# Completion signalling between PE, ACT and DVE for the mixed single-slot units of the pipelined expert stage

A Trainium2 kernel in raw Bass, reviewed for correctness before it was run.

## The reference

~~~python
import numpy as np
import jax
import jax.numpy as jnp
def _softmax(x, axis=-1):
    return jax.nn.softmax(x, axis=axis)
def _gelu(x):
    return jax.nn.gelu(x, approximate=True)
def _silu(x):
    return jax.nn.silu(x)
def _sigmoid(x):
    return jax.nn.sigmoid(x)
def _layernorm(x, axis=-1, eps=1e-05):
    m = jnp.mean(x, axis=axis, keepdims=True)
    v = jnp.var(x, axis=axis, keepdims=True)
    return (x - m) / jnp.sqrt(v + eps)
def _scatter_add(tgt, idx, src, axis=0):
    return tgt.at[idx].add(src)
def _segment_sum(src, seg, n):
    return jax.ops.segment_sum(src, seg, n)
kernel_name = 'mk_seq_preln_d1_jaxref_r4_1a1d56'
def setup_inputs(seed: int=0):
    np.random.seed(seed)
    _w = jnp.asarray
    def _L0_attn_setup():
        import jax, jax.numpy as jnp
        import numpy as np
        D_MODEL = 512
        D_INNER = 1024
        D_STATE = 16
        DT_RANK = 128
        D_CONV = 4
        EPS = 1e-05
        def _rmsnorm(x, w):
            return x * jax.lax.rsqrt(jnp.mean(jnp.square(x), axis=-1, keepdims=True) + EPS) * w
        def _depthwise_causal_conv(x, conv_w, conv_b):
            k = conv_w[:, None, :]
            y = jax.lax.conv_general_dilated(x, k, window_strides=(1,), padding=((D_CONV - 1, 0),), dimension_numbers=('NWC', 'WIO', 'NWC'), feature_group_count=D_INNER)
            return y + conv_b
        def _selective_scan(u, delta, A, B, C, D):
            deltaA = jnp.exp(jnp.einsum('bld,dn->bldn', delta, A))
            deltaBu = jnp.einsum('bld,bln,bld->bldn', delta, B, u)
            dA = jnp.moveaxis(deltaA, 1, 0)
            dBu = jnp.moveaxis(deltaBu, 1, 0)
            Ct = jnp.moveaxis(C, 1, 0)
            b, l, d = u.shape
            n = A.shape[1]
            def step(h, inputs):
                dA_t, dBu_t, C_t = inputs
                h = h * dA_t + dBu_t
                y = jnp.einsum('bdn,bn->bd', h, C_t)
                return (h, y)
            h0 = jnp.zeros((b, d, n), u.dtype)
            _, ys = jax.lax.scan(step, h0, (dA, dBu, Ct))
            y = jnp.moveaxis(ys, 0, 1)
            return y + u * D
        key = jax.random.key(seed)
        ks = jax.random.split(key, 10)
        b, l = (1, 256)
        s = 0.02
        x = jax.random.normal(ks[0], (b, l, D_MODEL), jnp.float32)
        w_norm = jnp.ones((D_MODEL,), jnp.float32)
        W_in = jax.random.normal(ks[1], (D_MODEL, 2 * D_INNER), jnp.float32) * s
        conv_w = jax.random.normal(ks[2], (D_CONV, D_INNER), jnp.float32) * 0.3
        conv_b = jnp.zeros((D_INNER,), jnp.float32)
        W_xp = jax.random.normal(ks[3], (D_INNER, DT_RANK + 2 * D_STATE), jnp.float32) * s
        W_dt = jax.random.normal(ks[4], (DT_RANK, D_INNER), jnp.float32) * s
        b_dt = jnp.full((D_INNER,), -4.0, jnp.float32)
        A_log = jnp.log(jnp.tile(jnp.arange(1, D_STATE + 1, dtype=jnp.float32), (D_INNER, 1)))
        D = jnp.ones((D_INNER,), jnp.float32)
        W_out = jax.random.normal(ks[5], (D_INNER, D_MODEL), jnp.float32) * s
        return dict(x=x, w_norm=w_norm, W_in=W_in, conv_w=conv_w, conv_b=conv_b, W_xp=W_xp, W_dt=W_dt, b_dt=b_dt, A_log=A_log, D=D, W_out=W_out)
    _L0_attn_in = _L0_attn_setup()
    def _L0_ffn_setup():
        import jax, jax.numpy as jnp
        import numpy as np
        from jax import lax
        H = 512
        I = 256
        E = 32
        K = 4
        SH_I = 512
        EPS = 1e-06
        def _rmsnorm(x, w, eps=EPS):
            var = jnp.mean(jnp.square(x.astype(jnp.float32)), axis=-1, keepdims=True)
            return (x * lax.rsqrt(var + eps)).astype(x.dtype) * w
        key = jax.random.key(seed)
        ks = jax.random.split(key, 8)
        s = lambda d: 1.0 / np.sqrt(d)
        return {'x': jax.random.normal(ks[0], (2, 512, H), jnp.float32), 'norm_w': jnp.ones((H,), jnp.float32), 'router_w': jax.random.normal(ks[1], (E, H), jnp.float32) * s(H), 'w1': jax.random.normal(ks[2], (E, H, 2 * I), jnp.float32) * s(H), 'w2': jax.random.normal(ks[3], (E, I, H), jnp.float32) * s(I), 'sg': jax.random.normal(ks[4], (H, SH_I), jnp.float32) * s(H), 'su': jax.random.normal(ks[5], (H, SH_I), jnp.float32) * s(H), 'sd': jax.random.normal(ks[6], (SH_I, H), jnp.float32) * s(SH_I)}
    _L0_ffn_in = _L0_ffn_setup()
    _d = {'L0_attn_x': _L0_attn_in['x'], 'L0_attn_w_norm': _L0_attn_in['w_norm'], 'L0_attn_W_in': _L0_attn_in['W_in'], 'L0_attn_conv_w': _L0_attn_in['conv_w'], 'L0_attn_conv_b': _L0_attn_in['conv_b'], 'L0_attn_W_xp': _L0_attn_in['W_xp'], 'L0_attn_W_dt': _L0_attn_in['W_dt'], 'L0_attn_b_dt': _L0_attn_in['b_dt'], 'L0_attn_A_log': _L0_attn_in['A_log'], 'L0_attn_D': _L0_attn_in['D'], 'L0_attn_W_out': _L0_attn_in['W_out'], 'L0_ffn_norm_w': _L0_ffn_in['norm_w'], 'L0_ffn_router_w': _L0_ffn_in['router_w'], 'L0_ffn_w1': _L0_ffn_in['w1'], 'L0_ffn_w2': _L0_ffn_in['w2'], 'L0_ffn_sg': _L0_ffn_in['sg'], 'L0_ffn_su': _L0_ffn_in['su'], 'L0_ffn_sd': _L0_ffn_in['sd']}
    _x0 = _d['L0_attn_x']
    _d['L0_attn_x'] = jax.random.normal(jax.random.fold_in(jax.random.key(seed), 1), (2, 1024, 512), dtype=_x0.dtype)
    del _x0
    return _d
def reference(L0_attn_x, L0_attn_w_norm, L0_attn_W_in, L0_attn_conv_w, L0_attn_conv_b, L0_attn_W_xp, L0_attn_W_dt, L0_attn_b_dt, L0_attn_A_log, L0_attn_D, L0_attn_W_out, L0_ffn_norm_w, L0_ffn_router_w, L0_ffn_w1, L0_ffn_w2, L0_ffn_sg, L0_ffn_su, L0_ffn_sd):
    def _L0_attn_ref(x, w_norm, W_in, conv_w, conv_b, W_xp, W_dt, b_dt, A_log, D, W_out):
        import jax, jax.numpy as jnp
        import numpy as np
        D_MODEL = 512
        D_INNER = 1024
        D_STATE = 16
        DT_RANK = 128
        D_CONV = 4
        EPS = 1e-05
        def _rmsnorm(x, w):
            return x * jax.lax.rsqrt(jnp.mean(jnp.square(x), axis=-1, keepdims=True) + EPS) * w
        def _depthwise_causal_conv(x, conv_w, conv_b):
            k = conv_w[:, None, :]
            y = jax.lax.conv_general_dilated(x, k, window_strides=(1,), padding=((D_CONV - 1, 0),), dimension_numbers=('NWC', 'WIO', 'NWC'), feature_group_count=D_INNER)
            return y + conv_b
        def _selective_scan(u, delta, A, B, C, D):
            deltaA = jnp.exp(jnp.einsum('bld,dn->bldn', delta, A))
            deltaBu = jnp.einsum('bld,bln,bld->bldn', delta, B, u)
            dA = jnp.moveaxis(deltaA, 1, 0)
            dBu = jnp.moveaxis(deltaBu, 1, 0)
            Ct = jnp.moveaxis(C, 1, 0)
            b, l, d = u.shape
            n = A.shape[1]
            def step(h, inputs):
                dA_t, dBu_t, C_t = inputs
                h = h * dA_t + dBu_t
                y = jnp.einsum('bdn,bn->bd', h, C_t)
                return (h, y)
            h0 = jnp.zeros((b, d, n), u.dtype)
            _, ys = jax.lax.scan(step, h0, (dA, dBu, Ct))
            y = jnp.moveaxis(ys, 0, 1)
            return y + u * D
        xn = _rmsnorm(x, w_norm)
        xz = xn @ W_in
        xs, res = jnp.split(xz, 2, axis=-1)
        xs = _depthwise_causal_conv(xs, conv_w, conv_b)
        xs = jax.nn.silu(xs)
        A = -jnp.exp(A_log)
        xdbc = xs @ W_xp
        dt_r = xdbc[..., :DT_RANK]
        B = xdbc[..., DT_RANK:DT_RANK + D_STATE]
        C = xdbc[..., DT_RANK + D_STATE:]
        delta = jax.nn.softplus(dt_r @ W_dt + b_dt)
        y = _selective_scan(xs, delta, A, B, C, D)
        y = y * jax.nn.silu(res)
        out = y @ W_out + x
        return out
    def _L0_ffn_ref(x, norm_w, router_w, w1, w2, sg, su, sd):
        import jax, jax.numpy as jnp
        import numpy as np
        from jax import lax
        H = 512
        I = 256
        E = 32
        K = 4
        SH_I = 512
        EPS = 1e-06
        def _rmsnorm(x, w, eps=EPS):
            var = jnp.mean(jnp.square(x.astype(jnp.float32)), axis=-1, keepdims=True)
            return (x * lax.rsqrt(var + eps)).astype(x.dtype) * w
        B, S, _ = x.shape
        residual = x
        h = _rmsnorm(x, norm_w)
        flat = h.reshape(-1, H)
        T = flat.shape[0]
        logits = flat.astype(jnp.float32) @ router_w.T
        scores = jax.nn.softmax(logits, axis=-1)
        topk_w, topk_ids = lax.top_k(scores, K)
        topk_w = topk_w / jnp.sum(topk_w, axis=-1, keepdims=True)
        ids = topk_ids.reshape(-1)
        sort_idx = jnp.argsort(ids)
        tok_idx = sort_idx // K
        xs = jnp.take(flat, tok_idx, axis=0)
        group_sizes = jnp.bincount(ids, length=E).astype(jnp.int32)
        gu = lax.ragged_dot(xs, w1, group_sizes)
        g, u = jnp.split(gu, 2, axis=-1)
        act = jax.nn.silu(g) * u
        ys = lax.ragged_dot(act, w2, group_sizes)
        y = jnp.zeros((T * K, H), ys.dtype).at[sort_idx].set(ys)
        routed = jnp.sum(y.reshape(T, K, H) * topk_w[..., None].astype(ys.dtype), axis=1)
        shared = jax.nn.silu(flat @ sg) * (flat @ su) @ sd
        out = residual + (routed + shared).reshape(B, S, H)
        return out
    x = L0_attn_x
    x = x + _L0_attn_ref(_layernorm(x, axis=-1), L0_attn_w_norm, L0_attn_W_in, L0_attn_conv_w, L0_attn_conv_b, L0_attn_W_xp, L0_attn_W_dt, L0_attn_b_dt, L0_attn_A_log, L0_attn_D, L0_attn_W_out)
    x = x + _L0_ffn_ref(_layernorm(x, axis=-1), L0_ffn_norm_w, L0_ffn_router_w, L0_ffn_w1, L0_ffn_w2, L0_ffn_sg, L0_ffn_su, L0_ffn_sd)
    return x
_drawn_inputs = setup_inputs
def setup_inputs(seed=0):
    import zlib
    import numpy as np
    out = dict(_drawn_inputs(seed))
    spreads = {'L0_attn_w_norm': (1.0, 0.2),
     'L0_attn_conv_b': (0.0, 0.1),
     'L0_attn_b_dt': (-4.0, 0.2),
     'L0_attn_D': (1.0, 0.2),
     'L0_ffn_norm_w': (1.0, 0.2)}
    factors = {}
    for name, (base, spread) in spreads.items():
        noise = np.random.default_rng([zlib.crc32(name.encode()), seed]).standard_normal(out[name].shape)
        drawn = base * np.exp(spread * noise) if base else spread * noise
        out[name] = jnp.asarray(drawn.astype(out[name].dtype))
    for name, factor in factors.items():
        out[name] = (out[name] * factor).astype(out[name].dtype)
    return out
~~~

## The kernel before

This version failed with a semaphore race:

~~~text
SemaphoreRace: PE (I-13601) increments semaphore 231:e_up_done from 2 to 3 and is not ordered after DVE (I-10582)'s wait for it >= 2, which can be met by PE (I-13574) (incremented it to 2) and also by this update: on hardware the wait may pass after either.
~~~

Parts that the change does not touch are left out, as marked.

~~~python
from contextlib import ExitStack
import numpy as np
import concourse.bass as bass
from concourse import mybir
ALU = mybir.AluOpType
ACT = mybir.ActivationFunctionType
AX = mybir.AxisListType
F32 = mybir.dt.float32
F16 = mybir.dt.float16
I32 = mybir.dt.int32
U32 = mybir.dt.uint32
P = 128
NB, LEN, DM = 2, 1024, 512
T = NB * LEN
TT = T // P
DI, NS, DR, KW = 1024, 16, 128, 4
KC = DM // P
DC = DI // P
SEG = 512
HALVES = LEN // SEG
NSEG = NB * HALVES
ST = SEG // P
Q = 4
NQ = NS // Q
E, FI, TOPK = 32, 256, 4
ROW = DM + E
FC = FI // P
SH = 512
RING = 4
PIECE = 32
GROUPS, PART, QUARTER = E // RING, P // 2, P // 4
SHARED, SLOTS = 5, 2 * RING + 1
MAIN = SHARED * SLOTS + (GROUPS - SHARED) * 2 * RING
SPARE = 5
REST = (T - 2 * P - PART) * TOPK // P + 2
NT = MAIN + REST
FREE_FROM = 18048
AHEAD = 6
EARLY = 4
EPS_LN, EPS_RMS_A, EPS_RMS_F = 1e-5, 1e-5, 1e-6
EXP_TABLES = "natural_log_exp_and_others"
# ... lines 42 to 49 left out
class Memory:
    def __init__(self, nc, offset):
        self.nc, self.free, self.home = nc, offset, {}
    def size(self, shape, dt):
        n = 2 if dt == F16 else 4
        for extent in shape[1:]:
            n *= extent
# ... lines 57 to 64 left out
def constants(nc, c, ctx, dram):
    sb = lambda name, shape, dt=F32: ctx.enter_context(nc.sbuf_tensor(name, shape, dt))
    c.ident, c.ones, c.tri = sb("ident", [P, P]), sb("ones", [P, P]), sb("tri", [P, P])
    c.made = ctx.enter_context(nc.semaphore("const_made"))
def front(nc, c, dram):
    ctx = ExitStack()
    with ctx:
        def sem(name):
            return ctx.enter_context(nc.semaphore(name))
        bank = [ctx.enter_context(nc.psum_tensor(f"bank{i}", [P, SEG], F32)) for i in range(8)]
# ... lines 75 to 106 left out
        HC, UNITS = SH // P, TT // ST * (SH // P)
# ... lines 108 to 115 left out
        fr_scale, fr_bias = new("fr_scale", [P, NSEG, ST]), new("fr_bias", [P, NSEG, ST])
        c.w1r, c.w2r = over("w1_ring", "c_rep", [P, RING, KC, 2 * FI]), over("w2_ring", "w_out", [P, RING, FC, DM])
        c.xg = over("xg", "xa", [P, AHEAD, ROW])
        c.xT = over("xT", "b_rep", [P, 2, KC, 2 * P])
        def turned(eng, n, u, v):
            for rows in range(0, P, PIECE):
                for cols in range(0, P, PIECE):
                    x = c.xg[rows:rows + PIECE, n % AHEAD, 0:DM].rearrange("p (k m) -> p k m", k=KC)[:, :, cols:cols + PIECE]
                    ins = eng.transpose(c.xT[cols:cols + PIECE, u % 2, :, v * P + rows:v * P + rows + PIECE], x)
            return ins
        c.turned = turned
# ... lines 127 to 155 left out
        NM = (T - 2 * P) // PART
# ... lines 157 to 167 left out
        HOT = 4
# ... lines 169 to 174 left out
        PLACED, RESTED, LISTED = E, 2 * E, 2 * E + 2 * REST
        names = ("const_ready small_loaded aneg_ready diag_ready xp_loaded out_loaded stat_done mv_ready ln_chain "
                 "rvar_ready ms_ready rrms_ready scales_ready pool_chain xn_ready tap_done "
                 "conv_chain xs_ready bcd_written sp_chain sp_ready delta_ready "
                 "du_made du_ready bq_made b3_made da_ready scan_done state_saved weighed cmul_done y_summed gate_done "
                 "xr_ready").split()
        S = {n: sem("m_" + n) for n in names}
# ... lines 182 to 192 left out
        f_names = ("blank_made blank_stored shared_loaded stat mv_ready ln_chain rvar_ready ms_ready rrms_ready pool_chain "
                   "scales_ready flat_ready base_made gate_done up_done silu_done act_ready "
                   "iota_made chain max_ready exp_done mask_ready weights_ready counted tables_ready tables_turned places_known hot_ready "
                   "placed listed upper_listed flat_scaled lt_done").split()
        F = {n: sem("f_" + n) for n in f_names}
# ... lines 198 to 203 left out
        NSM = 16 * len(small)
        LAST = NSEG * DC - 1
# ... lines 206 to 209 left out
        def by_pool(g, q):
            if leaving(g):
                return (0, 0)
            if q == NQ - 1:
                return (0, Q)
            return (Q // 2, Q) if q == NQ - 2 and dense(g) else (0, 0)
        def by_vector(g, q):
            a, b = by_pool(g, q)
            return (0, Q) if a == b else (0, a)
        v_count, p_count, nv, np_ = {}, {}, 0, 0
        for g in range(LAST + 1):
# ... lines 221 to 257 left out
        SINGLE = 2
# ... lines 259 to 268 left out
        def share_of(half):
            return range(half * DC // 2, (half + 1) * DC // 2) if half < SINGLE else range(half - SINGLE, half - SINGLE + 1)
        HALVED = ("out", "dtr", "bc")
        UNBANKED = ("lt", "gate", "up", "rt")
        def closing_items():
# ... lines 274 to 281 left out
            for u in range(1, UNITS):
                items += [gate(u)] + ([lt(3)] if u == 1 else []) + [up(u)]
                items += [rt(routing[u])] if u in routing else []
                items += [dn(i) for i in range(u - HC, u)] if u % HC == 0 else []
            items += [dn(i) for i in range(UNITS - HC, UNITS)]
            return items
        closing = closing_items()
        where, uses, held, turn = {}, [0] * 8, None, 0
        for it in opening + [it for g in range(LAST + 1) for gap in gap_items(g) for it in gap] + closing:
# ... lines 291 to 298 left out
            if it[0] in HALVED and it[3] == 1:
                held = None
                continue
            turn = 1 - turn if held is None else 1 - held
            where[key] = (turn, uses[turn])
            uses[turn] += 1
# ... lines 305 to 316 left out
        def gap_of(g, gap, kind, half=0):
            return [it for it in gap_items(g)[gap] if it[0] == kind and it[3] == half] if 0 <= g <= LAST else []
        xa_order = [("turn", 1, i) for i in range(ST)]
        for s in range(2, NSEG):
            xa_order += [("stat", s, i) for i in range(ST)] + [("turn", s, i) for i in range(ST)]
        xa_at = {k: (n % 2, n // 2 + 1) for n, k in enumerate(xa_order)}
        with nc.Block(no_gpsimd_drain=True) as block:
            @block.sync
            def _(eng):
# ... lines 326 to 343 left out
                def load_xa(kind, s, i):
# ... lines 345 to 347 left out
                    if n >= 2:
                        old, so, io = xa_order[n - 2]
                        if old == "stat":
                            eng.wait_ge(S["stat_done"], so * ST + io + 1)
                        else:
                            filled(eng, "turn", so, io)
                    eng.dma_start(xa[:, n % 2], dram.x[s * ST + i]).then_inc(xa_loaded[n % 2], 16)
# ... lines 355 to 468 left out
                def load_expert(e):
                    at = eng.value_load(c.expert_at[0:1, e:e + 1], min_val=0, max_val=E - 1)
                    ds = bass.ds(at, 1)
                    eng.dma_start(c.w1r[:, e], dram.w1[ds].rearrange("a p k n -> (a p) k n")).then_inc(c.w_landed[e], 16)
                    eng.dma_start(c.w2r[:, e], dram.w2[ds].rearrange("a p k n -> (a p) k n")).then_inc(c.w_landed[e], 16)
                def store_base(i):
# ... lines 475 to 506 left out
            def _(eng):
# ... lines 508 to 522 left out
                def normed(s, i):
# ... lines 524 to 526 left out
                    if s == 0:
                        x = h[:, 0, i, :]
                    else:
                        u, n = xa_at["turn", s, i]
                        x = xa[:, u]
# ... lines 532 to 558 left out
                def silu_z(g):
                    ps, taken = filled(eng, "z", g // DC, g)
                    after(eng, S["gate_done"], g - 1)
                    eng.activation(zs[:, g % 2], ps[:], ACT.Silu).then_inc(taken, 1)
                def dtr_out(s):
# ... lines 564 to 579 left out
                def spread_du(g):
                    eng.wait_ge(S["du_made"], g + 1)
                    if g:
                        eng.wait_ge(S["bq_made"], v_count[g - 1, NQ - 1])
                    else:
                        was_free(eng, 4)
                    eng.activation(du_ps[:], du[:], ACT.Copy).then_inc(S["du_ready"], 1)
# ... lines 587 to 700 left out
                def silu_gate(i):
                    eng.wait_ge(F["gate_done"], i + 1)
                    after(eng, F["act_ready"], i - 1)
                    eng.activation(gs[:, i % 2], gu_ps[i % 2][0][:], ACT.Silu).then_inc(F["silu_done"], 1)
# ... lines 705 to 740 left out
            def _(eng):
                def statistics(s, tiles):
                    if s >= NSEG:
                        return
                    for i in tiles:
                        if s < 2:
                            eng.wait_ge(x_loaded[s][i], 16)
                            x = h[:, s, i, :]
                        else:
                            u, n = xa_at["stat", s, i]
                            eng.wait_ge(xa_loaded[u], 16 * n)
# ... lines 752 to 762 left out
                def conv(s, j):
# ... lines 764 to 767 left out
                    for sft in range(1, KW):
                        if s % 2 == 0:
                            k = KW - sft
                            old = conv_b[:, j:j + 1].to_broadcast([P, KW - 1]) if sft == 1 else tail[:, j, 0:k]
                            link(eng.scalar_tensor_tensor(tail[:, j, 0:k], p[:, SEG - k:SEG], w[:, j, sft - 1:sft], old,
                                                          ALU.mult, ALU.add))
# ... lines 774 to 798 left out
                def scans(g, q):
                    s, d = divmod(g, DC)
                    spread_done(eng, g, q)
                    for j in range(Q):
                        eng.wait_ge(S["da_ready"], (g * NQ + q) * Q + j + 1)
                        col = d * NS + q * Q + j
                        init = 0.0 if s % 2 == 0 else state[:, col:col + 1]
                        eng.tensor_tensor_scan(h[:, q, j, :], da[j][:], h[:, q, j, :], init, ALU.mult, ALU.add)\
                            .then_inc(S["scan_done"], 1)
                def gate(g):
# ... lines 809 to 813 left out
                    read(eng, "z", s, g)
                    eng.tensor_tensor(x, y_ps[:], zs[:, g % 2], ALU.mult).then_inc(S["gate_done"], 1)
                statistics(0, range(ST))
                eng.wait_ge(S["small_loaded"], NSM)
# ... lines 818 to 846 left out
                def flat_stat(t):
                    g, i = divmod(t, ST)
                    if g < NSEG - 1:
                        eng.wait_ge(f_loaded[g], 16)
                    else:
                        read(eng, "out", g, i)
                    eng.bn_stats(f_st6[:, g, i, :], c.base[:, t, :]).then_inc(F["stat"], 1)
# ... lines 854 to 867 left out
                def mult(i):
                    eng.wait_ge(F["silu_done"], i + 1)
                    eng.wait_ge(F["up_done"], i + 1)
                    if i >= HC:
                        filled(eng, "dn", 0, i // HC * HC - 1)
# ... lines 873 to 1241 left out
            def _(eng):
# ... lines 1243 to 1247 left out
                def run(it):
# ... lines 1249 to 1254 left out
                    if kind == "turn":
                        eng.wait_ge(S["xn_ready"], s * ST + i + 1)
                        x = h[:, 0, i, :] if s == 0 else xa[:, xa_at["turn", s, i][0]]
                        for k in range(KC):
                            ins = eng.transpose(out[:, k * P:(k + 1) * P], x[:, k * P:(k + 1) * P], c.ident[:])
# ... lines 1260 to 1284 left out
                    elif kind == "out":
                        eng.wait_ge(S["out_loaded"], 16)
                        eng.wait_ge(S["gate_done"], s * DC + (half + 1) * (DC // 2))
                        for d in range(half * DC // 2, (half + 1) * DC // 2):
                            eng.matmul(out[:], xs[:, s % 2, d, i * P:(i + 1) * P], w_out[:, d, :], start=(d == 0), stop=False)
# ... lines 1290 to 1322 left out
                    elif kind in ("gate", "up"):
# ... lines 1324 to 1327 left out
                        after(eng, F["act_ready"], i - 1)
                        w, to, made = {"gate": (w_g, gu_ps[i % 2][0], "gate_done"), "up": (w_u, gu_ps[i % 2][1], "up_done")}[kind]
                        for k in range(KC):
                            ins = eng.matmul(to[:], w[:, k, f * P:(f + 1) * P], flT[:, group * ST:(group + 1) * ST, k, :],
# ... lines 1332 to 1357 left out
                def summed(g, q):
# ... lines 1359 to 1361 left out
                    if q == 0:
                        after(eng, S["gate_done"], g)
                        eng.wait_ge(S["diag_ready"], 1)
                        eng.wait_ge(S["xs_ready"], g + 1)
                        eng.matmul(y_ps[:], d_diag[:, d, :], xs[:, s % 2, d, :], start=True, stop=False)
                    eng.wait_ge(S["cmul_done"], g * NQ + q + 1)
                    for j in range(Q // 2 if folded(g, q) else Q):
                        ins = eng.matmul(y_ps[:], c.ident[:], h[:, q, j, :], start=False, stop=(q == NQ - 1 and j == Q - 1))
                    ins.then_inc(S["y_summed"], 1)
# ... lines 1371 to 1380 left out
def experts(nc, c, dram):
    ctx = ExitStack()
    with ctx:
        KEPT = 8
        g_ps = [ctx.enter_context(nc.psum_tensor(f"g_ps{i}", [P, 512], F32)) for i in range(2)]
        u_ps = [ctx.enter_context(nc.psum_tensor(f"u_ps{i}", [P, 512], F32)) for i in range(2)]
        y_ps = [ctx.enter_context(nc.psum_tensor(f"y_ps{i}", [P, 512], F32)) for i in range(2)]
        gathered, xg, xT = c.gathered, c.xg, c.xT
        mem = Memory(nc, c.late)
        sb = mem.new
# ... lines 1391 to 1393 left out
        which, into_upper, sent = sb("which", [P, 1], I32), sb("into_upper", [P, 1], I32), sb("sent", [P, 1])
        names = "xT_ready gate_done up_done silu_done act_ready aT_done aT_ready y_done y_ready share_ready".split()
        S = {n: ctx.enter_context(nc.semaphore("e_" + n)) for n in names}
        r_names = ("which_ready gathered xT_ready w_landed h_done act_ready aT_done aT_ready y_done share_ready "
                   "y_ready added sent").split()
        R = {n: ctx.enter_context(nc.semaphore("r_" + n)) for n in r_names}
        added = [ctx.enter_context(nc.semaphore(f"e_added{v}")) for v in range(2)]
        MIXED, JOINT = RING, SHARED * SLOTS
# ... lines 1402 to 1405 left out
        def places(n):
# ... lines 1407 to 1409 left out
            if k == MIXED:
                return [m * RING + 1, m * RING + 2, m * RING + 3]
            return [m * RING + (k if k < MIXED else k - 1) // 2]
        def last_slot(place):
            m, v = divmod(place, RING)
            return m * SLOTS + (1, MIXED, 6, 8)[v] if m < SHARED else JOINT + 2 * (place - SHARED * RING) + 1
        def shares(n):
            return n + 1 + 2 * min(SHARED, (n + SLOTS - MIXED) // SLOTS)
# ... lines 1418 to 1423 left out
        NU = SHARED * (RING + 1) + E - SHARED * RING
        def single(u):
            return len(slots_of(u)) == 1
        def singles(u):
            return sum(single(v) for v in range(u + 1))
        def last_of(u):
            return slots_of(u)[-1]
        def batch_size(b):
            return 3 if b < SHARED * RING and b % RING else 2
        def batch_of(n):
            return places(n)[-1]
# ... lines 1435 to 1449 left out
        with nc.Block(no_gpsimd_drain=True) as block:
            @block.sync
            def _(eng):
                for place in range(RING, E):
                    u = place % RING
                    at = eng.value_load(c.expert_at[0:1, place:place + 1], min_val=0, max_val=E - 1)
                    ds = bass.ds(at, 1)
                    eng.wait_ge(S["y_done"], last_slot(place - RING) + 1)
                    eng.dma_start(c.w1r[:, u], dram.w1[ds].rearrange("a p k n -> (a p) k n")).then_inc(c.w_landed[u], 16)
                    eng.dma_start(c.w2r[:, u], dram.w2[ds].rearrange("a p k n -> (a p) k n")).then_inc(c.w_landed[u], 16)
                def one_more(r):
                    eng.wait_ge(S["y_done"], MAIN)
                    eng.wait_ge(R["y_done"], r + 1)
                    for v in range(2):
                        ds = bass.ds(eng.value_load(c.rest_at[0:1, bass.ds(r * 2 + v, 1)], min_val=0, max_val=E - 1), 1)
                        eng.dma_start(c.w1r[:, v], dram.w1[ds].rearrange("a p k n -> (a p) k n")).then_inc(R["w_landed"], 16)
                        eng.dma_start(c.w2r[:, v], dram.w2[ds].rearrange("a p k n -> (a p) k n")).then_inc(R["w_landed"], 16)
                rest(eng, one_more)
            @block.gpsimd
            def _(eng):
                eng.sem_inc(R["sent"], 1)
                def gather(n):
                    after(eng, S["xT_ready"], n - AHEAD - 1)
                    if n >= AHEAD:
                        eng.wait_ge(S["share_ready"], shares(n - AHEAD))
                    eng.indirect_dma_start(out=xg[:, n % AHEAD, :], out_offset=None, in_=dram.flat,
                                           in_offset=bass.IndirectOffsetOnAxis(ap=c.slot_token[:, n:n + 1], axis=0))\
                        .then_inc(gathered[n % AHEAD], 16)
                def scatter(n, b):
                    eng.wait_ge(S["y_ready"], n + 1)
                    landed(eng, b - 1)
                    eng.indirect_dma_start(out=dram.out_rows,
                                           out_offset=bass.IndirectOffsetOnAxis(ap=c.slot_token[:, n:n + 1], axis=0),
                                           in_=y[:, n % KEPT, :], in_offset=None, compute_op=ALU.add).then_inc(added[b % 2], 16)
                def scatter_piece(n, v, b):
                    eng.wait_ge(S["y_ready"], n + 1)
                    landed(eng, b - 1)
                    part = pieces[v]
                    at = (c.slot_token, c.slot_upper, c.slot_last)[v][0:part.stop - part.start, n:n + 1]
                    eng.indirect_dma_start(out=dram.out_rows, out_offset=bass.IndirectOffsetOnAxis(ap=at, axis=0),
                                           in_=y[part, n % KEPT, :], in_offset=None, compute_op=ALU.add)\
                        .then_inc(added[b % 2], 16)
                for n in range(EARLY, AHEAD):
                    gather(n)
                eng.wait_ge(c.base_stored, 16 * TT)
                def turn(n):
                    if n >= 1 and n - 1 + AHEAD < MAIN:
                        gather(n - 1 + AHEAD)
                for m in range(SHARED):
                    first, b = m * SLOTS, m * RING
                    for n in (first, first + 1):
                        turn(n)
                        scatter(n, b)
                    for n in (first + 2, first + 3):
                        turn(n)
                        scatter(n, b + 1)
                    turn(first + MIXED)
                    scatter_piece(first + MIXED, 0, b + 1)
                    scatter_piece(first + MIXED, 1, b + 2)
                    for n in (first + 5, first + 6):
                        turn(n)
                        scatter(n, b + 2)
                    scatter_piece(first + MIXED, 2, b + 3)
                    for n in (first + 7, first + 8):
                        turn(n)
                        scatter(n, b + 3)
                for n in range(JOINT, MAIN):
                    turn(n)
                    scatter(n, places(n)[0])
                def passed(r, step):
                    eng.wait_ge(R["sent"], r * 4 + (1 + step))
                    eng.tensor_tensor(sent[:], c.ones[:, 0:1], c.ones[:, 0:1], ALU.mult).then_inc(R["sent"], 1)
                def one_more(r):
                    all_landed(eng)
                    eng.wait_ge(R["which_ready"], r * 2 + 2)
                    eng.wait_ge(S["xT_ready"], MAIN - 2)
                    eng.wait_ge(S["share_ready"], shares(MAIN - 1))
                    passed(r, 0)
                    eng.indirect_dma_start(out=xg[:, 0, :], out_offset=None, in_=dram.flat,
                                           in_offset=bass.IndirectOffsetOnAxis(ap=which[:, 0:1], axis=0)).then_inc(R["gathered"], 16)
                    eng.wait_ge(R["y_ready"], r + 1)
                    for v in range(2):
                        at = (which, into_upper)[v][0:PART, 0:1]
                        passed(r, 1 + v)
                        eng.indirect_dma_start(out=dram.out_rows, out_offset=bass.IndirectOffsetOnAxis(ap=at, axis=0),
                                               in_=y[halves[v], 0, :], in_offset=None, compute_op=ALU.add).then_inc(R["added"], 16)
                        eng.wait_ge(R["added"], r * 32 + 16 * (v + 1))
                    passed(r, 3)
                rest(eng, one_more)
                all_landed(eng)
            @block.scalar
            def _(eng):
                def silu_gate(u):
                    eng.wait_ge(S["gate_done"], u + 1)
                    if u >= 2:
                        eng.wait_ge(S["y_done"], last_of(u - 2) + 1)
                        if single(u - 2):
                            eng.wait_ge(S["aT_done"], singles(u - 2))
                    width = FI if single(u) else FC * 2 * P
                    eng.activation(act[:, u % 2, 0:width], g_ps[u % 2][:, 0:width], ACT.Silu).then_inc(S["silu_done"], 1)
                def act_turned(u):
                    eng.wait_ge(S["aT_done"], singles(u))
                    eng.activation(aT[:], u_ps[u % 2][:, 0:FI].rearrange("p (k t) -> p k t", k=FC), ACT.Copy)\
                        .then_inc(S["aT_ready"], 1)
                silu_gate(0)
                for u in range(NU):
                    if u + 1 < NU:
                        silu_gate(u + 1)
                    if single(u):
                        act_turned(u)
                def one_more(r):
                    eng.wait_ge(R["h_done"], r + 1)
                    eng.activation(act[:, 0, 0:FI], g_ps[0][:, 0:FI], ACT.Silu).then_inc(R["act_ready"], 1)
                    eng.wait_ge(R["aT_done"], r + 1)
                    eng.activation(aT[:], u_ps[0][:, 0:FI].rearrange("p (k t) -> p k t", k=FC), ACT.Copy)\
                        .then_inc(R["aT_ready"], 1)
                rest(eng, one_more)
            @block.vector
            def _(eng):
                def rows_turned(u):
                    after(eng, S["up_done"], u - 1)
                    for v, n in enumerate(slots_of(u)):
                        eng.wait_ge(gathered[n % AHEAD], 16 * (n // AHEAD + 1))
                        c.turned(eng, n, u, v).then_inc(S["xT_ready"], 1)
                def mult(u):
                    eng.wait_ge(S["silu_done"], u + 1)
                    eng.wait_ge(S["up_done"], u + 1)
                    a = act[:, u % 2]
                    if single(u):
                        ins = eng.tensor_tensor(a[:, 0:FI], a[:, 0:FI], g_ps[u % 2][:, FI:2 * FI], ALU.mult)
                    else:
                        ins = eng.tensor_tensor(a, a, u_ps[u % 2][:], ALU.mult)
                    ins.then_inc(S["act_ready"], 1)
                def shares_of(n):
                    u = n % AHEAD
                    eng.wait_ge(gathered[u], 16 * (n // AHEAD + 1))
                    rows = pieces if mixed(n) else (slice(0, P),)
                    for place, part in zip(places(n), rows):
                        at = eng.value_load(c.share_at[0:1, place:place + 1], min_val=1, max_val=E)
                        eng.tensor_scalar(share[part, u:u + 1], xg[part, u, bass.ds(at + (DM - 1), 1)], 0.0, None, ALU.add)\
                            .then_inc(S["share_ready"], 1)
                def weighted(n):
                    eng.wait_ge(S["y_done"], n + 1)
                    eng.wait_ge(S["share_ready"], shares(n))
                    if n >= KEPT:
                        landed(eng, batch_of(n - KEPT))
                    eng.tensor_scalar(y[:, n % KEPT, :], y_ps[n % 2][:], share[:, n % AHEAD:n % AHEAD + 1], None, ALU.mult)\
                        .then_inc(S["y_ready"], 1)
                rows_turned(1)
                mult(0)
                for u in range(NU):
                    if u + 2 < NU:
                        rows_turned(u + 2)
                    for n in slots_of(u - 1) if u else ():
                        shares_of(n)
                        weighted(n)
                    if u + 1 < NU:
                        mult(u + 1)
                for n in slots_of(NU - 1):
                    shares_of(n)
                    weighted(n)
                def one_more(r):
                    all_landed(eng)
                    eng.wait_ge(R["sent"], r * 4 + 1)
                    eng.tensor_scalar(which[:], c.slot_token[:, bass.ds(r + MAIN, 1)], 0.0, None, ALU.add).then_inc(R["which_ready"], 1)
                    eng.tensor_scalar(into_upper[0:PART, :], c.slot_upper[0:PART, bass.ds(r + MAIN, 1)], 0.0, None, ALU.add)\
                        .then_inc(R["which_ready"], 1)
                    eng.wait_ge(R["gathered"], r * 16 + 16)
                    eng.wait_ge(S["up_done"], NU)
                    c.turned(eng, 0, 0, 0).then_inc(R["xT_ready"], 1)
                    eng.wait_ge(R["act_ready"], r * 2 + 1)
                    eng.tensor_tensor(act[:, 0, 0:FI], act[:, 0, 0:FI], g_ps[0][:, FI:2 * FI], ALU.mult).then_inc(R["act_ready"], 1)
                    for v in range(2):
                        at = eng.value_load(c.rest_share[0:1, bass.ds(r * 2 + v, 1)], min_val=1, max_val=E)
                        eng.tensor_scalar(share[halves[v], 0:1], xg[halves[v], 0, bass.ds(at + (DM - 1), 1)], 0.0, None, ALU.add)\
                            .then_inc(R["share_ready"], 1)
                    eng.wait_ge(R["share_ready"], r * 2 + 2)
                    eng.wait_ge(R["y_done"], r + 2)
                    eng.tensor_scalar(y[:, 0, :], y_ps[0][:], share[:, 0:1], None, ALU.mult).then_inc(R["y_ready"], 1)
                rest(eng, one_more)
            @block.tensor
            def _(eng):
                eng.sem_inc(R["y_done"], 1)
                def both(out, turned, ring, k, n_k):
                    for v in range(2):
                        ins = eng.matmul(out[halves[v], :], turned[:, k, halves[v]], ring[:, v, k, :], start=(k == 0), stop=(k == n_k - 1))
                    return ins
                def each(out, turned, ring, k, n_k):
                    for v, owner in enumerate((1, 1, 2, 3)):
                        part = slice(v * QUARTER, (v + 1) * QUARTER)
                        ins = eng.matmul(out[part, :], turned[:, k, part], ring[:, owner, k, :], start=(k == 0), stop=(k == n_k - 1))
                    return ins
                def ready_for(u):
                    for place in places(slots_of(u)[0]):
                        eng.wait_ge(c.w_landed[place % RING], 32 * (place // RING + 1))
                    after(eng, S["xT_ready"], last_of(u) - 1)
                    after(eng, S["act_ready"], u - 1)
                def inner(u, out, first):
                    own = places(slots_of(u)[0])[0] % RING
                    for f in range(FC):
                        for k in range(KC):
                            ins = eng.matmul(out[:, f * 2 * P:(f + 1) * 2 * P], c.w1r[:, own, k, first + f * P:first + (f + 1) * P],
                                             xT[:, u % 2, k, :], start=(k == 0), stop=(k == KC - 1))
                    return ins
                def gate(u):
                    ready_for(u)
                    i = u % 2
                    if single(u):
                        for k in range(KC // 2):
                            each(g_ps[i], xT[:, i], c.w1r, k, KC)
                    else:
                        inner(u, g_ps[i], 0).then_inc(S["gate_done"], 1)
                def up(u):
                    i = u % 2
                    if single(u):
                        for k in range(KC // 2, KC):
                            ins = each(g_ps[i], xT[:, i], c.w1r, k, KC)
                        ins.then_inc(S["gate_done"], 1)
                        eng.sem_inc(S["up_done"], 1)
                    else:
                        inner(u, u_ps[i], FI).then_inc(S["up_done"], 1)
                def turn_act(u):
                    eng.wait_ge(S["act_ready"], u + 1)
                    for k in range(FC):
                        ins = eng.transpose(u_ps[u % 2][:, k * P:(k + 1) * P], act[:, u % 2, k * P:(k + 1) * P], c.ident[:])
                    ins.then_inc(S["aT_done"], 1)
                def down(u):
                    if single(u):
                        eng.wait_ge(S["aT_ready"], singles(u))
                    else:
                        eng.wait_ge(S["act_ready"], u + 1)
                    turned = act[:, u % 2].rearrange("p (f t) -> p f t", f=FC)
                    for v, n in enumerate(slots_of(u)):
                        i = n % 2
                        after(eng, S["y_ready"], n - 1)
                        for k in range(FC):
                            if single(u):
                                ins = each(y_ps[i], aT, c.w2r, k, FC)
                            else:
                                ins = eng.matmul(y_ps[i][:], turned[:, k, v * P:(v + 1) * P], c.w2r[:, places(n)[0] % RING, k, :],
                                                 start=(k == 0), stop=(k == FC - 1))
                        ins.then_inc(S["y_done"], 1)
                gate(0)
                up(0)
                for u in range(NU):
                    if u + 1 < NU:
                        gate(u + 1)
                    if single(u):
                        turn_act(u)
                    if u + 1 < NU:
                        up(u + 1)
                    down(u)
                def one_more(r):
                    eng.wait_ge(R["xT_ready"], r + 1)
                    eng.wait_ge(R["w_landed"], r * 64 + 64)
                    eng.wait_ge(S["act_ready"], NU)
                    for k in range(KC):
                        ins = both(g_ps[0], xT[:, 0], c.w1r, k, KC)
                    ins.then_inc(R["h_done"], 1)
                    eng.wait_ge(R["act_ready"], r * 2 + 2)
                    for k in range(FC):
                        ins = eng.transpose(u_ps[0][:, k * P:(k + 1) * P], act[:, 0, k * P:(k + 1) * P], c.ident[:])
                    ins.then_inc(R["aT_done"], 1)
                    eng.wait_ge(R["aT_ready"], r + 1)
                    eng.wait_ge(S["y_ready"], MAIN)
                    for k in range(FC):
                        ins = both(y_ps[0], aT, c.w2r, k, FC)
                    ins.then_inc(R["y_done"], 1)
                rest(eng, one_more)
def build(nc, dram):
    class Shared:
        pass
    c = Shared()
    with ExitStack() as ctx:
        constants(nc, c, ctx, dram)
        c.w_landed = [ctx.enter_context(nc.semaphore(f"w_landed{u}")) for u in range(RING)]
        c.gathered = [ctx.enter_context(nc.semaphore(f"e_gathered{u}")) for u in range(AHEAD)]
        c.base_stored = ctx.enter_context(nc.semaphore("base_stored"))
        c.weights_stored = ctx.enter_context(nc.semaphore("weights_stored"))
        front(nc, c, dram)
        experts(nc, c, dram)
class Dram:
    pass
def tensors(nc, arrays):
    def given(name):
        a = arrays[name]
        return nc.dram_tensor("in_" + name, a.shape, mybir.dt.from_np(a.dtype), kind="ExternalInput").ap()
    d = Dram()
    d.x, d.w_norm = given("x"), given("w_norm")
    d.w_in_x, d.w_in_res = given("w_in_x"), given("w_in_res")
    d.conv_w, d.conv_b = given("conv_w"), given("conv_b")
    d.b_dt, d.d_skip, d.a_log = given("b_dt"), given("d_skip"), given("a_log")
    d.w_xp, d.w_dt, d.w_out = given("w_xp"), given("w_dt"), given("w_out")
    d.norm_w, d.norm_row, d.router_w = given("norm_w"), given("norm_row"), given("router_w")
    d.sg, d.su, d.sd = given("sg"), given("su"), given("sd")
    d.w1, d.w2 = given("w1"), given("w2")
    d.bcd = nc.dram_tensor("bcd", (NB * HALVES, 2 * NS, SEG), F32, kind="Internal").ap()
    d.out = nc.dram_tensor("out", (TT + SPARE, P, DM), F32, kind="ExternalOutput").ap()
    d.out_rows = d.out.rearrange("t p n -> (t p) n")
    d.x1 = nc.dram_tensor("x1", (TT, P, DM), F32, kind="Internal").ap()
    d.flat = nc.dram_tensor("flat", (T + SPARE * P, ROW), F32, kind="Internal").ap()
    d.flat_seg = d.flat[0:T, 0:DM].rearrange("(s t p) n -> s p t n", t=ST, p=P)
    d.flat_w = d.flat[0:T, DM:ROW].rearrange("(t p) e -> p t e", p=P)
    d.x_seg = d.x.rearrange("(s t) p n -> s p t n", t=ST)
    d.x1_seg = d.x1.rearrange("(s t) p n -> s p t n", t=ST)
    return d
def kernel(**inputs):
    import concourse.bacc as bacc
    from concourse.bass_utils import run_bass_kernel_spmd as run
# ... lines 1759 to 1787 left out
~~~

## The change

The expert stage runs 37 units in a software pipeline. A unit is either two slots of one expert or one mixed slot whose rows belong to three experts. For a mixed unit, gate and up are accumulated together in one `g_ps` bank, half of the K steps in `gate(u)` and half in `up(u)`. The change hangs both increments on matmuls: `gate_done` on the last matmul of the first half and `up_done` on the last of the second. The bare `sem_inc` on PE goes away, and the SiLU of a mixed unit now waits for `up_done`, which marks the complete accumulation.

~~~diff
--- before.py
+++ after.py
@@ -1539,9 +1539,9 @@
                 all_landed(eng)
             @block.scalar
             def _(eng):
                 def silu_gate(u):
-                    eng.wait_ge(S["gate_done"], u + 1)
+                    eng.wait_ge(S["up_done" if single(u) else "gate_done"], u + 1)
                     if u >= 2:
                         eng.wait_ge(S["y_done"], last_of(u - 2) + 1)
                         if single(u - 2):
                             eng.wait_ge(S["aT_done"], singles(u - 2))
@@ -1655,18 +1655,18 @@
                     ready_for(u)
                     i = u % 2
                     if single(u):
                         for k in range(KC // 2):
-                            each(g_ps[i], xT[:, i], c.w1r, k, KC)
+                            ins = each(g_ps[i], xT[:, i], c.w1r, k, KC)
+                        ins.then_inc(S["gate_done"], 1)
                     else:
                         inner(u, g_ps[i], 0).then_inc(S["gate_done"], 1)
                 def up(u):
                     i = u % 2
                     if single(u):
                         for k in range(KC // 2, KC):
                             ins = each(g_ps[i], xT[:, i], c.w1r, k, KC)
-                        ins.then_inc(S["gate_done"], 1)
-                        eng.sem_inc(S["up_done"], 1)
+                        ins.then_inc(S["up_done"], 1)
                     else:
                         inner(u, u_ps[i], FI).then_inc(S["up_done"], 1)
                 def turn_act(u):
                     eng.wait_ge(S["act_ready"], u + 1)
~~~

## The check

The check is the build for the chip, then a run in the instruction-level simulator with its race detector on. The run must end, and the outputs must be finite and agree with the reference within bounds. The ways it can end:

A. it passes
B. a data race: two accesses to the same memory (SBUF, PSUM or DRAM) that nothing orders, a PSUM bank conflict among them
C. a semaphore race: a wait that different increments can meet, or an increment or clear that is not ordered with a wait and can change what the wait sees
D. deadlock or hang: instructions wait on each other for ever, whether the build finds the cycle, the simulator stops, or the run times out
E. NaN or inf turns up in an output or on the way
F. wrong values: finite, but they differ from the reference by more than the check allows
G. a read of memory that was never written or still holds another tile's data, or an access out of bounds
H. the build refuses the kernel: no space, an operand or instruction that the hardware rules do not allow, or a check of the builder such as low-precision accumulation
I. the chip stops the program with an error

## The review, before the run

**The changed semaphores.** `up_done` was raised for a mixed unit by `eng.sem_inc`, a sequencer instruction. The Trainium skill's PSUM page says such an increment can fire while earlier matmuls are still in flight, which fits the reported race on 2 to 3. Now every `gate_done` and `up_done` increment sits on a matmul, one per unit, 37 each. Matmuls complete in program order, so value u+1 means unit u. Safe.

**SiLU of a mixed unit.** `g_ps[u % 2]` is complete only after K step 3, in `up(u)`. `S["up_done" if single(u) else "gate_done"]` waits for exactly that. No wait targets the partial `gate_done` value of a mixed unit. Safe.

**PSUM reuse.** `gate(u)` overwrites `g_ps[u % 2]` after `act_ready >= u-1`, the multiply of unit u-2, which itself follows its SiLU. `turn_act(u)` writes `u_ps[u % 2]` after `act_ready >= u+1`. The evacuation to `aT` is awaited in `down(u)` before `up(u+2)`. Each quarter in `each` has its own 32-partition quadrant and its own start flag. Safe.

**Weights.** SP reloads a ring place after `y_done >= last_slot(place - RING) + 1`. The last slots 1, 4, 6, 8 cover the mixed slot. `w_landed` waits use the full 32 per load. Safe.

**Counts.** `shares(4)` is 7: four plain slots plus three pieces. MAIN = 45 + 24 = 69 and NU = 25 + 12 = 37. Consistent.

**The `xg` ring, the place that deserves least trust.** It has AHEAD = 6 buffers. `gather(n)` may refill one only after `share_ready >= shares(n - AHEAD)`. The slots of units 0 to 3 are (0,1), (2,3), (4), (5,6).

DVE runs in this order:
- Prologue: `rows_turned(1)`, `mult(0)`.
- u=0: `rows_turned(2)` (slot 4), `mult(1)`.
- u=1: `rows_turned(3)` (slots 5 and 6), and only then `shares_of(0)`, `weighted(0)`.

Slot 6 lives in buffer 0, so `rows_turned(3)` waits for `gathered[0] >= 16 * (6 // 6 + 1)`, which is 32. The first 16 came from slot 0.

The second 16 come from `gather(6)`. The Pool prologue issues only `range(EARLY, AHEAD)`, slots 4 and 5. `turn(0)` does nothing because of `n >= 1`. Then `scatter(0, b)` waits for `y_ready >= 1`. Only afterwards does `turn(1)` call `gather(6)`, which additionally waits for `share_ready >= 1`.

Both `y_ready` 1 and `share_ready` 1 come from `weighted(0)` and `shares_of(0)`, which sit behind `rows_turned(3)` in the in-order DVE stream. DVE waits for Pool and Pool waits for DVE. Four units must be held at once (the one being weighted through the one being turned): 7 slots with a mixed unit, 8 without, against 6 buffers.

PE gives no way out. After `up(2)` it reaches `down(1)`, whose slot 2 waits for `y_ready >= 1`. ACT can finish `silu_gate(2)`, then stops at `silu_gate(3)`, which needs PE to get to `gate(3)`.

**Why the earlier run did not show it.** From DVE, `up(2)` needs only `xT_ready >= 3` and `act_ready >= 1`, both met in DVE's prologue and trip 0. The race on `up_done` 2 to 3 therefore arises before this cycle closes. Removing the race lets execution reach it.

**Other suspicions.** The initial `sem_inc` on `R["sent"]` and `R["y_done"]` is ordered with later increments through `which_ready` and `w_landed`. The `rest` loops and numerics lie behind the blocked point. The helper `slots_of` is not shown, but `last_slot`, `places` and the scatter order fix its contents. `after(eng, sem, n)` reads consistently as a wait for n when n is positive.

A 5%, B 4%, C 5%, D 80%, E 1%, F 2%, G 1%, H 1%, I 1%.

Forecast: D.

## The result

The version deadlocked.

~~~text
DeadlockException: Deadlock detected!
simulate(): machine quiescent with 33 timeline(s) still parked — deadlock:
  core 0 I-10365: parked on SemWait { wait: SyncWait { sync_type: semaphore, id: 230, ant_name: Some("e_gate_done"), wait_mode: sem_ge_imm, wait_value: Some(4), wait_reg: None }, receive_overhead_ns: 4 }
  core 0 I-10602: parked on SemWait { wait: SyncWait { sync_type: semaphore, id: 105, ant_name: Some("e_gathered0"), wait_mode: sem_ge_imm, wait_value: Some(32), wait_reg: None }, receive_overhead_ns: 7 }
  core 0 I-10603: parked on DeviceAcquire { device: Engine { engine: DVE, component: WAIT_STAGE }, role: OTHER, parts: DeviceParts { mask: 65535, mode: 0 } }
  core 0 I-10604: parked on DeviceAcquire { device: Engine { engine: DVE, component: WAIT_STAGE }, role: OTHER, parts: DeviceParts { mask: 65535, mode: 0 } }
  core 0 I-10605: parked on DeviceAcquire { device: Engine { engine: DVE, component: WAIT_STAGE }, role: OTHER, parts: DeviceParts { mask: 65535, mode: 0 } }
  core 0 I-10606: parked on DeviceAcquire { device: Engine { engine: DVE, component: WAIT_STAGE }, role: OTHER, parts: DeviceParts { mask: 65535, mode: 0 } }
  core 0 I-10607: parked on DeviceAcquire { device: Engine { engine: DVE, component: WAIT_STAGE }, role: OTHER, parts: DeviceParts { mask: 65535, mode: 0 } }
  core 0 I-10608: parked on DeviceAcquire { device: Engine { engine: DVE, component: WAIT_STAGE }, role: OTHER, parts: DeviceParts { mask: 65535, mode: 0 } }
  core 0 I-10609: parked on DeviceAcquire { device: Engine { engine: DVE, component: WAIT_STAGE }, role: OTHER, parts: DeviceParts { mask: 65535, mode: 0 } }
  core 0 I-10610: parked on DeviceAcquire { device: Engine { engine: DVE, component: WAIT_STAGE }, role: OTHER, parts: DeviceParts { mask: 65535, mode: 0 } }
  core 0 I-10614: parked on DeviceAcquire { device: Engine { engine: DVE, component: ISSUE_QUEUE }, role: OTHER, parts: DeviceParts { mask: 65535, mode: 0 } }
  core 0 I-13603: parked on DeviceAcquire { device: Engine { engine: PE, component: WAIT_STAGE }, role: OTHER, parts: DeviceParts { mask: 65535, mode: 0 } }
  core 0 I-13603: parked on SemWait { wait: SyncWait { sync_type: semaphore, id: 237, ant_name: Some("e_y_ready"), wait_mode: sem_ge_imm, wait_value: Some(1), wait_reg: None }, receive_overhead_ns: 29 }
  core 0 I-13604: parked on DeviceAcquire { device: Engine { engine: PE, component: WAIT_STAGE }, role: OTHER, parts: DeviceParts { mask: 65535, mode: 0 } }
  core 0 I-13606: parked on DeviceAcquire { device: Engine { eng
~~~

## The repair

A later version passed the same check. Against the failing version:

~~~diff
--- before.py
+++ after.py
@@ -1375,26 +1375,26 @@
                     for q in range(NQ):
                         summed(g, q)
                         for it in gaps[q]:
                             run(it)
                 for it in closing:
                     run(it)
 def experts(nc, c, dram):
     ctx = ExitStack()
     with ctx:
-        KEPT = 8
+        KEPT, SHARES, LEAD = 8, 12, 3
         g_ps = [ctx.enter_context(nc.psum_tensor(f"g_ps{i}", [P, 512], F32)) for i in range(2)]
         u_ps = [ctx.enter_context(nc.psum_tensor(f"u_ps{i}", [P, 512], F32)) for i in range(2)]
         y_ps = [ctx.enter_context(nc.psum_tensor(f"y_ps{i}", [P, 512], F32)) for i in range(2)]
         gathered, xg, xT = c.gathered, c.xg, c.xT
         mem = Memory(nc, c.late)
         sb = mem.new
-        share = sb("share", [P, AHEAD])
+        share = sb("share", [P, SHARES])
         act, aT = sb("act", [P, 2, FC * 2 * P]), sb("aT", [P, FC, P])
         y = sb("y", [P, KEPT, DM])
         which, into_upper, sent = sb("which", [P, 1], I32), sb("into_upper", [P, 1], I32), sb("sent", [P, 1])
         names = "xT_ready gate_done up_done silu_done act_ready aT_done aT_ready y_done y_ready share_ready".split()
         S = {n: ctx.enter_context(nc.semaphore("e_" + n)) for n in names}
         r_names = ("which_ready gathered xT_ready w_landed h_done act_ready aT_done aT_ready y_done share_ready "
                    "y_ready added sent").split()
         R = {n: ctx.enter_context(nc.semaphore("r_" + n)) for n in r_names}
         added = [ctx.enter_context(nc.semaphore(f"e_added{v}")) for v in range(2)]
@@ -1483,24 +1483,24 @@
                                            in_=y[:, n % KEPT, :], in_offset=None, compute_op=ALU.add).then_inc(added[b % 2], 16)
                 def scatter_piece(n, v, b):
                     eng.wait_ge(S["y_ready"], n + 1)
                     landed(eng, b - 1)
                     part = pieces[v]
                     at = (c.slot_token, c.slot_upper, c.slot_last)[v][0:part.stop - part.start, n:n + 1]
                     eng.indirect_dma_start(out=dram.out_rows, out_offset=bass.IndirectOffsetOnAxis(ap=at, axis=0),
                                            in_=y[part, n % KEPT, :], in_offset=None, compute_op=ALU.add)\
                         .then_inc(added[b % 2], 16)
-                for n in range(EARLY, AHEAD):
+                for n in range(EARLY, AHEAD + LEAD):
                     gather(n)
                 eng.wait_ge(c.base_stored, 16 * TT)
                 def turn(n):
-                    if n >= 1 and n - 1 + AHEAD < MAIN:
-                        gather(n - 1 + AHEAD)
+                    if n >= 1 and n - 1 + AHEAD + LEAD < MAIN:
+                        gather(n - 1 + AHEAD + LEAD)
                 for m in range(SHARED):
                     first, b = m * SLOTS, m * RING
                     for n in (first, first + 1):
                         turn(n)
                         scatter(n, b)
                     for n in (first + 2, first + 3):
                         turn(n)
                         scatter(n, b + 1)
                     turn(first + MIXED)
@@ -1565,54 +1565,54 @@
                         .then_inc(R["aT_ready"], 1)
                 rest(eng, one_more)
             @block.vector
             def _(eng):
                 def rows_turned(u):
                     after(eng, S["up_done"], u - 1)
                     for v, n in enumerate(slots_of(u)):
                         eng.wait_ge(gathered[n % AHEAD], 16 * (n // AHEAD + 1))
                         c.turned(eng, n, u, v).then_inc(S["xT_ready"], 1)
+                        shares_of(n)
                 def mult(u):
                     eng.wait_ge(S["silu_done"], u + 1)
                     eng.wait_ge(S["up_done"], u + 1)
                     a = act[:, u % 2]
                     if single(u):
                         ins = eng.tensor_tensor(a[:, 0:FI], a[:, 0:FI], g_ps[u % 2][:, FI:2 * FI], ALU.mult)
                     else:
                         ins = eng.tensor_tensor(a, a, u_ps[u % 2][:], ALU.mult)
                     ins.then_inc(S["act_ready"], 1)
                 def shares_of(n):
                     u = n % AHEAD
-                    eng.wait_ge(gathered[u], 16 * (n // AHEAD + 1))
                     rows = pieces if mixed(n) else (slice(0, P),)
                     for place, part in zip(places(n), rows):
                         at = eng.value_load(c.share_at[0:1, place:place + 1], min_val=1, max_val=E)
-                        eng.tensor_scalar(share[part, u:u + 1], xg[part, u, bass.ds(at + (DM - 1), 1)], 0.0, None, ALU.add)\
+                        eng.tensor_scalar(share[part, n % SHARES:n % SHARES + 1], xg[part, u, bass.ds(at + (DM - 1), 1)], 0.0, None, ALU.add)\
                             .then_inc(S["share_ready"], 1)
                 def weighted(n):
                     eng.wait_ge(S["y_done"], n + 1)
                     eng.wait_ge(S["share_ready"], shares(n))
                     if n >= KEPT:
                         landed(eng, batch_of(n - KEPT))
-                    eng.tensor_scalar(y[:, n % KEPT, :], y_ps[n % 2][:], share[:, n % AHEAD:n % AHEAD + 1], None, ALU.mult)\
+                    eng.tensor_scalar(y[:, n % KEPT, :], y_ps[n % 2][:], share[:, n % SHARES:n % SHARES + 1], None, ALU.mult)\
                         .then_inc(S["y_ready"], 1)
+                for n in slots_of(0):
+                    shares_of(n)
                 rows_turned(1)
                 mult(0)
                 for u in range(NU):
                     if u + 2 < NU:
                         rows_turned(u + 2)
                     for n in slots_of(u - 1) if u else ():
-                        shares_of(n)
                         weighted(n)
                     if u + 1 < NU:
                         mult(u + 1)
                 for n in slots_of(NU - 1):
-                    shares_of(n)
                     weighted(n)
                 def one_more(r):
                     all_landed(eng)
                     eng.wait_ge(R["sent"], r * 4 + 1)
                     eng.tensor_scalar(which[:], c.slot_token[:, bass.ds(r + MAIN, 1)], 0.0, None, ALU.add).then_inc(R["which_ready"], 1)
                     eng.tensor_scalar(into_upper[0:PART, :], c.slot_upper[0:PART, bass.ds(r + MAIN, 1)], 0.0, None, ALU.add)\
                         .then_inc(R["which_ready"], 1)
                     eng.wait_ge(R["gathered"], r * 16 + 16)
                     eng.wait_ge(S["up_done"], NU)
~~~

## Which parts matter

Each of these was run through the same check:

- the repair without its part at lines 1585 to 1585 (from `eng.wait_ge(gathered[u], 16 * (n // AHEAD + 1))`) of the failing version: passed the check
- the repair without its part at lines 1391 to 1492 (from `share = sb("share", [P, AHEAD])`) of the failing version: was refused by the build ("IndexError: slice (Some(6), Some(7), None) for dimension 1 is out of range [0, 6] for [128, 6] /   line 1567, in experts: @block.vector /   line 1604, in _: rows_turned(u + 2)")
- the repair without its part at lines 1589 to 1598 (from `eng.tensor_scalar(share[part, u:u + 1], xg[part, u, bass.ds(at + (DM -`) of the failing version: read memory that it had not written, or went out of bounds ("RuntimeError: Attempt to read data for sbuf tensor share_8895 (id: 145) accessed memory that's potentially conflicting with /   - flat_T_97 (line 64, ")
- the repair without its part at lines 1604 to 1609 (from `shares_of(n)`) of the failing version: failed with a data race ("RaceCondition: Single-core race (core 0) / READ(share_8895) without proper synchronization with prior op WRITE(share_8895) which is DVE instruction #1330, but this READ is only synchronized with DVE instructions through #1275. / Prior Instruction I-10771 : DVE TensorScalarPtr out=[dt.float32@share_8895_set:[[12, 128], [1, 1]]] in=[dt.float32@xg_119_set:R[DVE_tmp_10776][[3264, 128], [1, 1]], 0] op0=AluOpType.add reverse0=False op1=AluOpType.bypass reverse1=False apply_transpose=False is_tensor_scalar_addr=False is_scalar_tensor_tensor=False is_tensor_tens")
- only the part of the repair at lines 1384 to 1384 (from `KEPT = 8`) of the failing version: deadlocked, as before
- only the part of the repair at lines 1585 to 1585 (from `eng.wait_ge(gathered[u], 16 * (n // AHEAD + 1))`) of the failing version: deadlocked, as before

## Why

**The fault.** The cycle lies in lines that the change did not touch: the order of `rows_turned`, `shares_of` and `weighted` on DVE, and the order of `turn` and `scatter` on Pool.

The first units are 0 = slots (0, 1), 1 = (2, 3), 2 = (4), 3 = (5, 6). `xg` has AHEAD = 6 buffers, so slot 6 uses buffer 0 again.

DVE in code order:
- before the loop: `rows_turned(1)`, `mult(0)`
- trip 0: `rows_turned(2)`, `mult(1)`
- trip 1: `rows_turned(3)`, then `shares_of(0)`, `weighted(0)`

Pool in code order: `gather(4)`, `gather(5)`, `turn(0)` (does nothing, because of `n >= 1`), `scatter(0, b)`, `turn(1)` = `gather(6)`.

On DVE, `rows_turned(3)` waits for `gathered[0]` at 16 * (6 // 6 + 1) = 32, and only `gather(6)` brings the second 16. On Pool, `gather(6)` stands behind `scatter(0, b)`, which waits for `y_ready` 1. That comes from `weighted(0)`, which stands behind `rows_turned(3)` on DVE. There is a second hold: `gather(6)` itself waits for `share_ready >= shares(0)` = 1, raised by `shares_of(0)`, also behind `rows_turned(3)`.

**The message fits.**
- `e_gathered0` >= 32 is slot 6 in `rows_turned(3)`.
- `e_y_ready` >= 1 is PE in `down(1)`, slot 2, after `up(2)`.
- `e_gate_done` >= 4 is `silu_gate(3)` on ACT, which needs `gate(3)`; on PE that stands after `down(1)`.

PE and ACT are victims. The printed list is cut off and shows no Pool line, so Pool's place is read from the code.

The earlier version stopped on the race at I-13601, PE raising `up_done` from 2 to 3. PE's parked wait here is I-13603. The cycle was probably already there, but no run carried the earlier version past the race.

**The repair.** Two changes break the two holds.
- `range(EARLY, AHEAD + LEAD)` issues gathers 6, 7 and 8 ahead of `scatter(0, b)`, and the new `turn` keeps that lead of three.
- `shares_of` now runs with the transposes: for slots 0 and 1 before `rows_turned(1)`, and for the rest inside `rows_turned`. A buffer is thus free once its rows are turned and its share is copied, long before `weighted`.

The count closes. If f is the first slot to be weighted in a trip, DVE must first turn at most slot f + 7. `turn(f)` has by then issued `gather(f + 8)`, or the prologue has issued up to slot 8. `xg` keeps its six buffers. This cures the order; it does not merely silence the checker.

Up to eight shares may now wait, so `share` grows to 12 columns.

**What the part runs decide.**
- Without lines 1391 to 1492 the build refuses column 6 of a six-column `share`. This shows that the new index `n % SHARES` needs the wider tile. The prologue's gather lead is in the same part and the changed lines of `turn` are in none of the listed parts, so the need for the lead was not tested apart.
- Without lines 1589 to 1598 `share` is read unwritten. That part also holds the shares of slots 0 and 1; by count, column 1 has no writer before `weighted(1)`.
- Without lines 1604 to 1609 each share is written twice, `share_ready` runs ahead, and `weighted` no longer waits for the latest write.
- The wait at line 1585 has nothing to do with the fault. Dropping it alone still deadlocked, and the repair passes with it kept.
- The constants alone change nothing.

**Not settled.** Neither the lead alone nor the moved `shares_of` alone was run. By the code each leaves one hold standing.

## On a chip

The fault would hang a chip too: the cycle is made of semaphore waits in the engines' own program order, and no timing satisfies them. The Trainium skill's page on debugging hangs names an unsatisfiable set of semaphore waits as a cause of kernel hangs, so an execution timeout is to be expected; no chip run is shown.

## The review in hindsight

The review was right in letter and in cause. The deciding step was to write the DVE stream trip by trip and compute "`gathered[0] >= 16 * (6 // 6 + 1)`, which is 32", then to find that `gather(6)` sits in `turn(1)`, behind `scatter(0, b)`.

It also found the second hold, `share_ready >= 1`, which matters: the repair had to deal with both. The tool's printed waits on `e_gathered0`, `e_y_ready` and `e_gate_done` are the three places it named for DVE, PE and ACT.

It did not stop at the changed semaphores, which it closed correctly. It asked instead why the earlier run had not reached this point, and showed that `up(2)` can run before the cycle closes. No real flaw shows.

## What to carry to other kernels

When a change removes an early failure, trace the code that the earlier run never reached, since a fault there has had no chance to show. For a ring that one engine fills and another drains, write both streams in code order and check that the refill a consumer waits for does not stand behind a wait on that consumer's own later work. Count the slots in use at the deepest point of the software pipeline against the number of buffers, and free a buffer once its last real read has completed. When a producer step moves earlier, remove the old call, or its semaphore count runs ahead of the data.
